# A change to a kernel

A Trainium2 kernel in Tile for eight cores. Each change is traced through the code before it is run; then its result is given, and at the end why.

## The inputs

From the reference program:

~~~python
kernel_name = 'mk_adj_resnorm_d2_adj_r2_9dc927'
~~~

The reference program's inputs, by name, type and shape, before any split over the cores:

~~~text
x: bfloat16 [4096, 128]
adj: bfloat16 [4096, 4096]
L0_gnn_gat_W: bfloat16 [3, 128, 128]
L0_gnn_gat_a: bfloat16 [3, 256, 1]
L0_gnn_edge_Wih: bfloat16 [384, 128]
L0_gnn_edge_Whh: bfloat16 [384, 128]
L0_gnn_edge_bih: bfloat16 [384]
L0_gnn_edge_bhh: bfloat16 [384]
L0_gnn_node_Wih: bfloat16 [384, 128]
L0_gnn_node_Whh: bfloat16 [384, 128]
L0_gnn_node_bih: bfloat16 [384]
L0_gnn_node_bhh: bfloat16 [384]
L1_gnn_W: bfloat16 [128, 128]
~~~

## The kernel

This version passes the check below.

~~~python
from contextlib import ExitStack
import concourse.bass as bass
from bass_rust import RuntimeValue
from concourse import mybir
from concourse.masks import make_identity
BF = mybir.dt.bfloat16
F32 = mybir.dt.float32
ALU = mybir.AluOpType
AF = mybir.ActivationFunctionType
AX = mybir.AxisListType
PSUM = bass.MemoryType.PSUM
N, H, NH = 4096, 128, 3
RPC = N // 8
NT = RPC // 128
NJ = N // 128
KW = 32
HK = NH * KW
STEP = 64.0
SIG = 11.0
SHIFT = 34.74771391695638
FLOOR = 2.1e-14
TWO66 = float(2 ** 66)
EPS = 1e-5
SPAN = (KW - 1) * STEP + 56.0
MASKED = -9e15
def plan_tiles(n_y, n_p):
    ys = [int((k + 0.3) * (NJ - 4) / n_y) for k in range(n_y)]
    rest = [j for j in range(NJ) if j not in ys]
    gap = (len(rest) - 5) / n_p
    pls = [rest[1 + int(k * gap)] for k in range(n_p)]
    kinds = {j: "Y" if j in ys else ("P" if j in pls else "S") for j in range(NJ)}
    lat = 0.15
    act, dve, pool, pe = 0.3, 2.4, 0.0, 3.0
    steps = []
    e_q = list(rest)
    t_ready, bank_free = [], [1.0] * NH
    l_q = list(ys)
    y_q = []
    m_s, m_p = [], []
    es_free, ep_free = [0.0] * 3, [0.0] * 3
    left = NJ * NH
    while left:
        cand = []
        if e_q:
            j = e_q[0]
            fr = ep_free if kinds[j] == "P" else es_free
            if fr:
                cand.append((max(act, fr[0]), 0, "E", j))
        if m_p:
            cand.append((max(pool, m_p[0][0]), 1, "MP", m_p[0][1]))
        dv = []
        if m_s:
            dv.append((max(dve, m_s[0][0]), 0, "MS", m_s[0][1]))
        if y_q:
            dv.append((max(dve, y_q[0][0]), 0 if len(m_s) < 2 else 1, "Y", y_q[0][1]))
        if dv:
            dv.sort(key=lambda c: (c[0], c[1] if c[2] == "Y" else 0.5))
            cand.append((dv[0][0], 2, dv[0][2], dv[0][3]))
        pv = []
        if l_q and len(bank_free) == NH:
            pv.append((max(pe, bank_free[-1]), 0, "L", l_q[0]))
        if t_ready:
            t_ready.sort()
            pv.append((max(pe, t_ready[0][0]), 1, "N", t_ready[0][1]))
        if pv:
            pv.sort(key=lambda c: (c[0], c[1]))
            cand.append((pv[0][0], 3, pv[0][2], pv[0][3]))
        cand.sort(key=lambda c: (c[0], c[1]))
        t, _, k, v = cand[0]
        if k == "E":
            e_q.pop(0)
            (ep_free if kinds[v] == "P" else es_free).pop(0)
            for h in range(NH):
                steps.append(("E", v, h))
            act = t + 3 * 0.571
            (m_p if kinds[v] == "P" else m_s).append((act + lat, v))
        elif k == "MP":
            m_p.pop(0)
            steps.append(("M", v, 0))
            pool = t + 3.05
            ep_free.append(pool + lat)
            t_ready += [(pool + lat, (v, h)) for h in range(NH)]
        elif k == "MS":
            m_s.pop(0)
            steps.append(("M", v, 0))
            dve = t + 0.87
            es_free.append(dve + lat)
            t_ready += [(dve + lat, (v, h)) for h in range(NH)]
        elif k == "Y":
            y_q.pop(0)
            steps.append(("Y",) + v)
            dve = t + 0.602
            bank_free.append(dve + lat)
            t_ready.append((dve + lat, v))
        elif k == "L":
            l_q.pop(0)
            bank_free.clear()
            steps.append(("L", v, 0))
            pe = t + 0.38
            y_q += [(pe + lat, (v, h)) for h in range(NH)]
        else:
            t_ready.pop(0)
            steps.append(("N",) + v)
            pe = t + 0.265
            left -= 1
    return kinds, steps
def input_shard_spec():
    return {}
def kernel(tc, ins, outs):
    nc = tc.nc
    out = outs[0]
    adj, x = ins["adj"], ins["x"]
    pid = nc.partition_id()
    groups = [list(range(8))]
    kinds, steps = plan_tiles(12, 10)
    with ExitStack() as ctx:
        cst = ctx.enter_context(tc.tile_pool(name="cst", bufs=1))
        big = ctx.enter_context(tc.tile_pool(name="big", bufs=1))
        ps = ctx.enter_context(tc.tile_pool(name="ps", bufs=1, space=PSUM))
        ctx.enter_context(tc.manual_schedule())
        ph1 = ExitStack()
        natp = ph1.enter_context(tc.tile_pool(name="natp", bufs=1))
        def bank(b, nm, shape=(128, RPC), dt=F32):
            return ps.tile(list(shape), dt, tag=f"b{b}", name=nm)
        xb = [big.tile([128, 4, 128], BF, name=f"xb{r}") for r in range(8)]
        nat = [natp.tile([128, NT, 512], BF, name=f"nat{r}") for r in range(8)]
        def load_x(r, eng):
            blk = (pid + r) % 8
            eng.dma_start(out=xb[r][:], in_=x[bass.ds(blk * 512, 512), :].rearrange("(p t) h -> p t h", t=4))
        def load_adj(r, eng):
            blk = (pid + r) % 8
            return eng.dma_start(out=nat[r][:], in_=adj[bass.ds(pid * RPC, RPC), bass.ds(blk * 512, 512)].rearrange("(p t) c -> p t c", t=NT))
        rows = cst.tile([18, 128], BF, name="rows")
        gw = cst.tile([128, NH, 128], BF, name="gw")
        wn = cst.tile([128, 13, 128], BF, name="wn")
        epst = cst.tile([128, 1], F32, name="epst")
        scr = cst.tile([128, 1], F32, name="scr")
        load_x(0, nc.sync)
        load_adj(0, nc.sync)
        load_adj(1, nc.sync)
        load_x(1, nc.sync)
        load_adj(2, nc.sync)
        load_adj(3, nc.sync)
        nc.scalar.dma_start(out=rows[0:6, :], in_=ins["L0_gnn_gat_a"][:, :, :].rearrange("h (s f) o -> (h s) (f o)", s=2))
        nc.scalar.dma_start(out=gw[:], in_=ins["L0_gnn_gat_W"][:, :, :].rearrange("h k m -> k h m"))
        nc.vector.memset(epst[:], EPS)
        nc.scalar.activation(scr[:], epst[:], AF.Sign)
        for k, nm in enumerate(["edge_bih", "edge_bhh", "node_bih", "node_bhh"]):
            nc.scalar.dma_start(out=rows[6 + 3 * k:9 + 3 * k, :], in_=ins["L0_gnn_" + nm][:].rearrange("(g f) -> g f", g=3))
        idb = cst.tile([128, 128], BF, name="idb")
        idf = cst.tile([128, 128], F32, name="idf")
        nid = cst.tile([128, 128], BF, name="nid")
        kst = cst.tile([128, KW], F32, name="kst")
        ckp = cst.tile([128, KW], F32, name="ckp")
        onesb = cst.tile([128, 1], BF, name="onesb")
        make_identity(nc, idb[:])
        nc.gpsimd.iota(kst[:], [[1, KW]], base=0, channel_multiplier=0, allow_small_or_imprecise_dtypes=True)
        nc.vector.tensor_copy(idf[:], idb[:])
        nc.vector.tensor_scalar(nid[:], idb[:], -1.0, 1.0, ALU.mult, ALU.add)
        nc.vector.memset(onesb[:], 1.0)
        nc.vector.tensor_scalar(ckp[:], kst[:], STEP, SHIFT, ALU.mult, ALU.add)
        idv = idb[0:HK, 0:HK].rearrange("p (h k) -> p h k", h=NH)
        Dm = cst.tile([HK, NH, KW], BF, name="Dm")
        nc.gpsimd.memset(Dm[:], 0.0)
        nc.gpsimd.tensor_copy(Dm[:, :, 1:KW], idv[:, :, 0:KW - 1])
        nc.gpsimd.tensor_tensor(Dm[:, :, 0:KW - 1], Dm[:, :, 0:KW - 1], idv[:, :, 0:KW - 1], ALU.subtract)
        pk0 = cst.tile([HK, 1], F32, name="pk0")
        k31 = cst.tile([HK, 1], F32, name="k31")
        neg1 = cst.tile([HK, 1], F32, name="neg1")
        nc.vector.memset(neg1[:], -1.0)
        nc.vector.tensor_reduce(pk0[:], idv[:, :, 0], AX.X, ALU.add)
        nc.vector.tensor_reduce(k31[:], idv[:, :, KW - 1], AX.X, ALU.add)
        nc.vector.tensor_scalar(k31[:], k31[:], -1.0, 1.0, ALU.mult, ALU.add)
        hmk = cst.tile([HK, NH], F32, name="hmk")
        nc.gpsimd.memset(hmk[:], 0.0)
        for h in range(NH):
            nc.gpsimd.memset(hmk[32 * h:32 * h + 32, h:h + 1], 1.0)
        hmb = cst.tile([HK, NH], BF, name="hmb")
        nc.gpsimd.tensor_scalar(hmb[:], hmk[:], k31[:], None, ALU.mult)
        colp = bank(0, "colp", (128, 1024), BF)
        nc.tensor.transpose(colp[:, 0:6], rows[0:6, :], idb[0:6, 0:6])
        gwp = bank(2, "gwp", (128, 1024), BF)
        for h in range(NH):
            nc.tensor.transpose(gwp[:, h * 128:(h + 1) * 128], gw[:, h, :], idb[:])
        xtp = bank(1, "xtp", (128, 1024), BF)
        for t in range(4):
            nc.tensor.transpose(xtp[:, t * 128:(t + 1) * 128], xb[0][:, t, :], idb[:])
        acol = cst.tile([128, 6], BF, name="acol")
        nc.vector.tensor_copy(acol[:], colp[:, 0:6])
        gwT = cst.tile([128, NH, 128], BF, name="gwT")
        nc.vector.tensor_copy(gwT[:].rearrange("p a b -> p (a b)"), gwp[:, 0:384])
        xT = cst.tile([128, 512], BF, name="xT")
        nc.scalar.copy(xT[:], xtp[:, 0:512])
        wap = bank(3, "wap", (128, 6))
        for h in range(NH):
            nc.tensor.matmul(wap[:, 2 * h:2 * h + 2], lhsT=gwT[:, h, :], rhs=acol[:, 2 * h:2 * h + 2], start=True, stop=True)
        wab = cst.tile([128, 2, 6], BF, name="wab")
        nc.vector.tensor_copy(wab[:, 0, :], wap[:])
        nc.vector.tensor_tensor(wab[:, 1, :], wap[:], wab[:, 0, :], ALU.subtract)
        up = bank(4, "up", (128, NT, 12))
        for t in range(NT):
            nc.tensor.matmul(up[:, t, :], lhsT=xT[:, t * 128:(t + 1) * 128], rhs=wab[:].rearrange("p a b -> p (a b)"), start=True, stop=True)
        u32 = cst.tile([128, NT, 6], F32, name="u32")
        uo = cst.tile([128, NT, 2, 6], BF, name="uo")
        nc.vector.tensor_reduce(u32[:], up[:].rearrange("p t (a s) -> p t s a", a=2), AX.X, ALU.add)
        nc.vector.tensor_copy(uo[:, :, 0, :], u32[:])
        u_last = nc.vector.tensor_tensor(uo[:, :, 1, :], u32[:], uo[:, :, 0, :], ALU.subtract)
        ub_all = cst.tile([128, 16, NT * 12], BF, name="ub_all")
        with tc.collective(replica_groups=groups, shared_outs=[ub_all[:]], sems=1) as cc:
            (recv,) = cc.sems
            src = uo[:].rearrange("p t a b -> p (t a b)")
            inc = cc.remote_dma_broadcast_einops(ub_all[:, 0:8, :], src, remote_sem=recv, repeat="R p f -> S p R f")
            inc += cc.remote_dma_broadcast_einops(ub_all[:, 8:16, :], src, remote_sem=recv, repeat="R p f -> S p R f")
            cc.wait_inc(recv, inc, acquire=[ub_all[:]])
        ub = cst.tile([128, NJ, 12], BF, name="ub")
        for r in range(4, 8):
            d = load_adj(r, nc.sync)
            if r == 4:
                tc.add_manual_dep(d.ins, u_last.ins.name, mybir.DependencyInfo(mybir.DependencyClass.Sync, mybir.DependencyReason.DATA), reason="keep the queue short until u is sent")
        for r in range(2, 8):
            load_x(r, nc.sync)
        for k, nm in enumerate(["edge_Wih", "edge_Whh", "node_Wih", "node_Whh"]):
            nc.sync.dma_start(out=wn[:, 3 * k:3 * k + 3, :], in_=ins["L0_gnn_" + nm][:, :].rearrange("(p g) f -> p g f", g=3))
        nc.sync.dma_start(out=wn[:, 12, :], in_=ins["L1_gnn_W"][:, :])
        At = [big.tile([128, 2, RPC], BF, name=f"At{q}") for q in range(NJ // 2)]
        Pt = [natp.tile([128, 2, RPC], BF, name=f"Pt{q}") for q in range(NJ // 2)]
        mn = cst.tile([128, NJ // 2], F32, name="mn")
        def At_(jt):
            return At[jt // 2][:, jt % 2, :]
        def Pt_(jt):
            return Pt[jt // 2][:, jt % 2, :]
        dnm = cst.tile([128, NT, 128], F32, name="dnm")
        dn = cst.tile([128, NT], F32, name="dn")
        dnp1 = cst.tile([128, NT], F32, name="dnp1")
        dnh = cst.tile([128, NT], BF, name="dnh")
        pu = bank(5, "pu", (128, NT, 12))
        def gather_u(r):
            for jj in range(4):
                jt = 4 * r + jj
                for t in range(NT):
                    nc.tensor.matmul(pu[:, t, :], lhsT=Pt_(jt)[:, t * 128:(t + 1) * 128], rhs=ub[:, jt, :], start=(jt == 0 and t == 0), stop=(jt == NJ - 1), skip_group_check=True)
        nsp = bank(4, "nsp")
        def gather_x(j0, j1):
            for jt in range(j0, j1):
                nc.tensor.matmul(nsp[:], lhsT=xb[jt // 4][:, jt % 4, :], rhs=At_(jt), start=(jt == 0), stop=(jt == NJ - 1))
        for r in range(8):
            natv = nat[r][:].rearrange("p t (q s) -> p t s q", s=4)
            if r == 0:
                for t in range(NT):
                    sq = natv[:, t, t, :]
                    nc.vector.tensor_tensor(dnm[:, t, :], sq, idb[:], ALU.mult)
                    nc.vector.tensor_tensor(sq, sq, nid[:], ALU.mult)
            for s in range(2):
                q = 2 * r + s
                tp = bank(q % 4, f"atp{q}", (128, 2, 512), BF)
                for b in range(2):
                    for t in range(NT):
                        nc.tensor.transpose(tp[:, b, t * 128:(t + 1) * 128], natv[:, t, 2 * s + b, :], idb[:])
                nc.vector.tensor_scalar(At[q][:], tp[:], 1.0, None, ALU.mult, ALU.min, accum_out=mn[:, q:q + 1])
                if q % 2 == 0 or q % 4 == 1:
                    nc.scalar.activation(Pt[q][:], tp[:], AF.Sign)
                else:
                    nc.vector.tensor_scalar(Pt[q][:], At[q][:], 0.0, None, ALU.is_gt)
            if r == 1:
                nc.vector.tensor_copy(ub[:].rearrange("p j c -> p (j c)"), ub_all[:].rearrange("p a b -> p (a b)")[:, bass.ds(pid * (NT * 12), NJ * 12)])
            if r == 3:
                nc.vector.tensor_reduce(dn[:], dnm[:], AX.X, ALU.add)
                nc.vector.tensor_scalar(dnp1[:], dn[:], 1.0, None, ALU.add)
                nc.vector.tensor_copy(dnh[:], dn[:])
            if 2 <= r < 7:
                gather_u(r - 2)
            if r == 7:
                gather_u(5)
                gather_u(6)
            if 3 <= r < 7:
                gather_x(2 * r - 6, 2 * r - 4)
        gather_u(7)
        e_own = cst.tile([128, NT, 4], F32, name="e_own")
        etmp = cst.tile([128, NT, NH], F32, name="etmp")
        mn1 = cst.tile([128, 1], F32, name="mn1")
        nc.vector.tensor_reduce(mn1[:], mn[:], AX.X, ALU.min)
        nc.vector.tensor_scalar(e_own[:, :, 3:4].rearrange("p t c -> p (t c)"), mn1[:].to_broadcast([128, NT]), 0.0, -1e30, ALU.is_lt, ALU.mult)
        nc.vector.tensor_reduce(etmp[:], pu[:].rearrange("p t (a h s) -> p s t h a", a=2, s=2)[:, 0], AX.X, ALU.add)
        nc.vector.scalar_tensor_tensor(e_own[:, :, 0:NH], etmp[:], 0.2, etmp[:], ALU.mult, ALU.max)
        e_all = cst.tile([128, 16, NT * 4], F32, name="e_all")
        with tc.collective(replica_groups=groups, shared_outs=[e_all[:]], sems=1) as cc:
            (recv,) = cc.sems
            src = e_own[:].rearrange("p t s -> p (t s)")
            inc = cc.remote_dma_broadcast_einops(e_all[:, 0:8, :], src, remote_sem=recv, repeat="R p f -> S p R f")
            inc += cc.remote_dma_broadcast_einops(e_all[:, 8:16, :], src, remote_sem=recv, repeat="R p f -> S p R f")
            cc.wait_inc(recv, inc, acquire=[e_all[:]])
        wT = cst.tile([128, 13, 128], BF, name="wT")
        for k in range(4):
            tp = bank((6, 1, 3, 7)[k], f"wtp{k}", (128, 1024), BF)
            for g in range(3):
                nc.tensor.transpose(tp[:, g * 128:(g + 1) * 128], wn[:, 3 * k + g, :], idb[:])
            if k == 0:
                nc.tensor.transpose(tp[:, 384:512], wn[:, 12, :], idb[:])
            nc.vector.tensor_copy(wT[:, 3 * k:3 * k + 3, :].rearrange("f a b -> f (a b)").rearrange("f (p g) -> f g p", g=3), tp[:, 0:384].rearrange("f (g p) -> f g p", g=3))
            if k == 0:
                nc.scalar.copy(wT[:, 12, :], tp[:, 384:512])
        gather_x(8, 14)
        mp = bank(2, "mp", (128, 1024), BF)
        nc.tensor.transpose(mp[:, 512:530], rows[:], idb[0:18, 0:18])
        for t in range(NT):
            nc.tensor.transpose(mp[:, t * 128:(t + 1) * 128], dnh[:, t:t + 1].to_broadcast([128, 128]), idb[:])
        bia = cst.tile([128, 12], F32, name="bia")
        nc.scalar.copy(bia[:], mp[:, 518:530])
        dnb = cst.tile([128, RPC], BF, name="dnb")
        nc.scalar.copy(dnb[:], mp[:, 0:512])
        brz = cst.tile([128, 2, 2], F32, name="brz")
        for g in range(2):
            nc.gpsimd.tensor_tensor(brz[:, g, :], bia[:, 6 * g:6 * g + 2], bia[:, 6 * g + 3:6 * g + 5], ALU.add)
        efl = e_all[:].rearrange("p a b -> p (a b)")
        em1 = cst.tile([128, NH + 1], F32, name="em1")
        emx = cst.tile([128, NH], F32, name="emx")
        nc.vector.tensor_reduce(em1[:, 0:NH], efl[:, 0:128].rearrange("p (j h) -> p h j", h=4)[:, 0:NH], AX.X, ALU.max)
        emp = bank(0, "emp", (128, 4, 128))
        for h in range(NH):
            nc.tensor.transpose(emp[:, h, :], em1[:, h:h + 1].to_broadcast([128, 128]), idf[:])
        hnp = bank(1, "hnp")
        nc.tensor.matmul(hnp[:], lhsT=wT[:, 11, :], rhs=xT[:], start=True, stop=True)
        hep = bank(3, "hep")
        nc.tensor.matmul(hep[:], lhsT=wT[:, 5, :], rhs=xT[:], start=True, stop=True)
        hn = cst.tile([128, RPC], BF, name="hn")
        he = cst.tile([128, RPC], BF, name="he")
        nc.scalar.activation(hn[:], hnp[:], AF.Identity, bias=bia[:, 11:12])
        nc.scalar.activation(he[:], hep[:], AF.Identity, bias=bia[:, 5:6])
        wgi = cst.tile([128, NH, 3, 128], BF, name="wgi")
        wgps = []
        for h in range(NH):
            wp = bank((2, 6, 7)[h], f"wgp{h}", (128, 384))
            nc.tensor.matmul(wp[:], lhsT=gwT[:, h, :], rhs=wT[:, 6:9, :].rearrange("p a b -> p (a b)"), start=True, stop=True)
            wgps.append(wp)
        nc.scalar.copy(wgi[:, 1].rearrange("p a b -> p (a b)"), wgps[1][:])
        gather_x(14, 22)
        dg = cst.tile([128, NT, 128], BF, name="dg")
        ej = cst.tile([128, NJ, 4], F32, name="ej")
        nc.vector.tensor_copy(ej[:].rearrange("p a b -> p (a b)"), efl[:, bass.ds(pid * (NT * 4), 8 * NT * 4)])
        nc.vector.tensor_reduce(emx[:], emp[:, 0:NH, :], AX.X, ALU.max)
        epj = ej[:, :, 0:NH]
        xe = cst.tile([128, NJ, NH], F32, name="xe")
        nc.vector.tensor_tensor(xe[:], epj, emx[:].unsqueeze(1).to_broadcast([128, NJ, NH]), ALU.subtract)
        sw = bank(6, "sw", (HK, RPC))
        wpool = ph1.enter_context(tc.tile_pool(name="wpool", bufs=4))
        wTy, args, wws, wtps = {}, {}, {}, {}
        CH = [(0, 2), (2, 4)] + [(4 * c, 4 * c + 4) for c in range(1, 8)]
        nC = len(CH)
        def w_arg(c):
            j0, j1 = CH[c]
            n = (j1 - j0) * NH
            arg = args[c] = wpool.tile([128, 4 * NH, KW], F32, tag="arg", name=f"arg{c}")
            xec = xe[:, j0:j1, :].rearrange("p j h -> p (j h)")
            nc.vector.tensor_tensor(arg[:, 0:n], xec.unsqueeze(2).to_broadcast([128, n, KW]), ckp[:].unsqueeze(1).to_broadcast([128, n, KW]), ALU.add)
            nc.vector.tensor_scalar(arg[:, 0:n], arg[:, 0:n], SHIFT, None, ALU.min)
        def w_exp(c):
            n = (CH[c][1] - CH[c][0]) * HK
            ww = wws[c] = wpool.tile([128, 4, HK], BF, tag="ww", name=f"ww{c}")
            nc.scalar.activation(ww[:].rearrange("p j k -> p (j k)")[:, 0:n], args[c][:].rearrange("p j k -> p (j k)")[:, 0:n], AF.Exp)
        def w_mm(c):
            j0, j1 = CH[c]
            yj = [jt for jt in range(j0, j1) if kinds[jt] == "Y"]
            if yj:
                wtps[c] = bank((3, 5)[c % 2], f"wyp{c}", (128, 1024), BF)
            for jt in range(j0, j1):
                nc.tensor.matmul(sw[:], lhsT=wws[c][:, jt - j0, :], rhs=Pt_(jt), start=(jt == 0), stop=(jt == NJ - 1))
            for k, jt in enumerate(yj):
                nc.tensor.transpose(wtps[c][0:HK, k * 128:(k + 1) * 128], wws[c][:, jt - j0, :], idb[:])
        def w_tab(c):
            j0, j1 = CH[c]
            yj = [jt for jt in range(j0, j1) if kinds[jt] == "Y"]
            if yj:
                wT4 = big.tile([HK, len(yj), 128], BF, name=f"wT4_{c}")
                nc.scalar.activation(wT4[:].rearrange("p a b -> p (a b)"), wtps[c][0:HK, 0:len(yj) * 128], AF.Copy, scale=1.0 / TWO66)
                for k, jt in enumerate(yj):
                    wTy[jt] = wT4[:, k, :]
        flg = cst.tile([128, 1], mybir.dt.int32, name="flg")
        def range_flag():
            lo = cst.tile([128, 1], F32, name="lo")
            hi = cst.tile([128, 1], F32, name="hi")
            nc.vector.tensor_reduce(em1[:, NH:NH + 1], efl[:, 0:128], AX.X, ALU.min)
            nc.tensor.transpose(emp[:, NH, :], em1[:, NH:NH + 1].to_broadcast([128, 128]), idf[:])
            nc.vector.tensor_reduce(hi[:], emx[:], AX.X, ALU.max)
            nc.vector.tensor_reduce(lo[:], emp[:, NH, :], AX.X, ALU.min)
            nc.vector.tensor_scalar(flg[:], hi[:], lo[:], SPAN, ALU.subtract, ALU.is_gt)
        for c in range(nC + 2):
            if c < nC:
                w_arg(c)
                w_exp(c)
                w_mm(c)
                if c == 3:
                    range_flag()
            if c in (1, 2):
                nc.scalar.copy(wgi[:, 2 * (c - 1)].rearrange("p a b -> p (a b)"), wgps[2 * (c - 1)][:])
            if c >= 2:
                w_tab(c - 2)
        eb = cst.tile([128, NJ, NH], F32, name="eb")
        nc.vector.tensor_scalar(eb[:], xe[:], SIG, None, ALU.subtract)
        gather_x(22, 24)
        nsT = cst.tile([128, RPC], BF, name="nsT")
        ind = cst.tile([HK, RPC], BF, name="ind")
        nc.vector.tensor_scalar(ind[:], sw[:], FLOOR, None, ALU.is_le)
        nc.scalar.activation(scr[:], epst[:], AF.Sigmoid)
        kr = bank(5, "kr", (128, 2, NT, NH))
        for t in range(NT):
            nc.tensor.matmul(kr[:, 0, t, :], lhsT=ind[:, t * 128:(t + 1) * 128], rhs=hmb[:], start=True, stop=True)
        ohp = bank(7, "ohp", (HK, RPC))
        nc.tensor.matmul(ohp[:], lhsT=Dm[:].rearrange("p h k -> p (h k)"), rhs=ind[:], start=True, stop=True)
        krb = cst.tile([128, NT, NH], BF, name="krb")
        nc.vector.tensor_copy(krb[:], kr[:, 0])
        l01 = bank(0, "l01", (128, 2, RPC), BF)
        l2 = bank(1, "l2", (128, RPC), BF)
        lsb = [l01[:, 0, :], l01[:, 1, :], l2[:]]
        for h in range(NH):
            for t in range(NT):
                nc.tensor.transpose(lsb[h][:, t * 128:(t + 1) * 128], krb[:, t, h:h + 1].to_broadcast([128, 128]), idb[:])
        gather_x(24, 28)
        OH = cst.tile([HK, RPC], BF, name="OH")
        nc.vector.tensor_scalar(OH[:], ohp[:], pk0[:], None, ALU.add)
        S1 = cst.tile([HK, RPC], F32, name="S1")
        nc.vector.scalar_tensor_tensor(S1[:], sw[:], 1e-14, OH[:], ALU.max, ALU.mult)
        ph1.close()
        late = ctx.enter_context(tc.tile_pool(name="late", bufs=1))
        ph2 = ExitStack()
        wk = ph2.enter_context(tc.tile_pool(name="wk", bufs=1))
        flr = nc.alloc_registers("unsafe")
        def load_flag(*engines):
            for reg in flr.handles:
                if reg.engine in engines:
                    nc.reg_load(reg, flg[0:1, 0:1])
        load_flag(mybir.EngineType.Pool, mybir.EngineType.SP)
        srow = kr[:, 1]
        for t in range(NT):
            nc.tensor.matmul(srow[:, t, :], lhsT=S1[:, t * 128:(t + 1) * 128], rhs=hmk[:], start=True, stop=True)
        rS = cst.tile([128, NT, NH], F32, name="rS")
        rH = cst.tile([128, NT, NH], BF, name="rH")
        rL = cst.tile([128, NT, NH], BF, name="rL")
        def inv_steps(n):
            if n == 0:
                nc.vector.tensor_scalar(rS[:], srow, NH / TWO66, None, ALU.mult)
            elif n == 1:
                nc.vector.reciprocal(rS[:], rS[:])
            elif n == 2:
                nc.vector.tensor_copy(rH[:], rS[:])
            elif n == 3:
                nc.vector.tensor_tensor(rL[:], rS[:], rH[:], ALU.subtract)
        na = [bank(3 + h, f"na{h}") for h in range(NH)]
        nyb = nE = 0
        Ts, Es = {}, {}
        cnt = {}
        nN = {h: 0 for h in range(NH)}
        depth = {"TS": 4, "TY": 4, "TP": 3, "ES": 3, "EP": 3}
        yps = {}
        YB = (2, 6, 7)
        rSb = late.tile([128, NH, RPC], F32, name="rSb")
        def slot(cls, nm):
            i = cnt.get(cls, 0)
            cnt[cls] = i + 1
            return wk.tile([128, NH, RPC], BF, tag=f"{cls}{i % depth[cls]}", name=f"{cls}_{nm}")
        er = cst.tile([128, RPC], BF, name="er")
        ez = cst.tile([128, RPC], BF, name="ez")
        en = cst.tile([128, RPC], BF, name="en")
        ed = cst.tile([128, RPC], BF, name="ed")
        dE = cst.tile([128, RPC], BF, name="dE")
        nDV = nL = 0
        nEt = sum(1 for k, _, _ in steps if k == "E")
        tail_dv = None
        egate = {}
        def edge_gates():
            pr, pz = bank(YB[0], "epr"), bank(YB[1], "epz")
            for k, pp in ((0, pr), (1, pz)):
                nc.tensor.matmul(pp[:], lhsT=wT[:, 3 + k, :], rhs=xT[:], start=True, stop=False)
                nc.tensor.matmul(pp[:], lhsT=wT[:, k, :], rhs=nsT[:], start=False, stop=True)
            pi = bank(0, "epi")
            nc.tensor.matmul(pi[:], lhsT=wT[:, 2, :], rhs=nsT[:], start=True, stop=False)
            nc.scalar.activation(er[:], pr[:], AF.Sigmoid, bias=brz[:, 0, 0:1])
            nc.scalar.activation(ez[:], pz[:], AF.Sigmoid, bias=brz[:, 0, 1:2])
            rb = [bank(b, f"rb{h}") for h, b in enumerate((1, YB[2], YB[0]))]
            for h in range(NH):
                for t in range(NT):
                    for m, rr in enumerate((rH, rL)):
                        nc.tensor.matmul(rb[h][:, t * 128:(t + 1) * 128], lhsT=rr[:, t, h:h + 1].to_broadcast([128, 128]), rhs=idb[:], start=(t == 0 and m == 0), stop=(m == 1), skip_group_check=True)
            for h in range(NH):
                nc.scalar.copy(rSb[:, h, :], rb[h][:])
            return pi
        nLt = sum(1 for k, _, _ in steps if k == "L")
        nYt = NH * nLt
        nY = 0
        for kd, jt, h in steps:
            if kd == "E":
                if h == 0:
                    Es[jt] = slot("E" + kinds[jt], jt)
                nc.scalar.activation(Es[jt][:, h, :], lsb[h], AF.Sigmoid, bias=eb[:, jt, h:h + 1], scale=STEP)
                nE += 1
            elif kd == "L":
                for hh in range(NH):
                    yps[jt, hh] = bank(YB[hh], f"y{jt}_{hh}")
                for hh in range(NH):
                    nc.tensor.matmul(yps[jt, hh][:], lhsT=wTy[jt][32 * hh:32 * hh + 32, :], rhs=OH[32 * hh:32 * hh + 32, :], start=True, stop=True)
                nL += 1
                if nL == 1:
                    gather_x(28, NJ)
                    nc.scalar.copy(nsT[:], nsp[:])
            elif kd == "Y":
                if h == 0:
                    Ts[jt] = slot("TY", jt)
                nc.vector.tensor_tensor(Ts[jt][:, h, :], yps[jt, h][:], At_(jt), ALU.mult)
            elif kd == "M":
                Ts[jt] = slot("T" + kinds[jt], jt)
                eng = nc.gpsimd if kinds[jt] == "P" else nc.vector
                eng.tensor_tensor(Ts[jt][:], Es[jt][:], At_(jt).unsqueeze(1).to_broadcast([128, NH, RPC]), ALU.mult)
            else:
                nc.tensor.matmul(na[h][:], lhsT=xb[jt // 4][:, jt % 4, :], rhs=Ts[jt][:, h, :], start=(nN[h] == 0), stop=(nN[h] == NJ - 1))
                nN[h] += 1
            nY += kd == "Y"
            if tail_dv is None and nE == nEt and nY == nYt:
                pi = edge_gates()
                tail_dv = nDV
            if kd == "Y" or (kd == "M" and kinds[jt] == "S"):
                inv_steps(nDV)
                nDV += 1
                if nDV == 12:
                    load_flag(mybir.EngineType.PE, mybir.EngineType.DVE)
                if tail_dv is not None and nDV == tail_dv + 2:
                    nc.vector.tensor_tensor(ed[:], he[:], er[:], ALU.mult)
                    nc.tensor.matmul(pi[:], lhsT=idb[:], rhs=ed[:], start=False, stop=True)
                    nc.scalar.activation(en[:], pi[:], AF.Tanh, bias=bia[:, 2:3])
        nab = cst.tile([128, NH, RPC], BF, name="nab")
        for t in range(NT):
            nc.gpsimd.tensor_scalar(dg[:, t, :], idb[:], dnp1[:, t:t + 1], None, ALU.mult)
        for h in range(NH):
            nc.vector.tensor_tensor(nab[:, h, :], na[h][:], rSb[:, h, :], ALU.mult)
        ph2.close()
        def exact():
            with tc.tile_pool(name="ex1", bufs=1) as sp:
                eS = sp.tile([128, NJ, 6], F32, name="eS")
                ubs = sp.tile([128, NJ, 6, 2], BF, name="ubs")
                ubv = ub[:].rearrange("p j (c s) -> p j c s", s=2)
                for s in range(2):
                    nc.vector.tensor_copy(ubs[:, :, :, s], ubv[:, :, :, 1 - s])
                with tc.tile_pool(name="ex2", bufs=1) as sq, tc.For_i(0, 8, 1) as i:
                    blk = (pid + i) % 8
                    full = sq.tile([128, 8, NT, 512], BF, name="full")
                    for r in range(8):
                        nc.sync.dma_start(out=full[:, r], in_=adj[bass.ds(blk * 512, 512), bass.ds(((pid + r) % 8) * 512, 512)].rearrange("(p t) c -> p t c", t=NT))
                    fv = full[:].rearrange("p r t (q s) -> p r t s q", s=4)
                    for t in range(NT):
                        sqr_ = fv[:, bass.ds(i, 1), t, t, :].rearrange("p a q -> p (a q)")
                        nc.vector.tensor_tensor(sqr_, sqr_, nid[:], ALU.mult)
                    pe = bank(5, "xpe", (128, NT, 12))
                    for jt in range(NJ):
                        tp = bank(jt % 2, f"xtp{jt}", (128, RPC), BF)
                        for t in range(NT):
                            nc.tensor.transpose(tp[:, t * 128:(t + 1) * 128], fv[:, jt // 4, t, jt % 4, :], idb[:])
                        pm = sq.tile([128, 2, RPC], BF, tag=f"pm{jt % 2}", name=f"pm{jt}")
                        nc.vector.tensor_scalar(pm[:, 0], tp[:], 0.0, None, ALU.is_gt)
                        nc.vector.tensor_scalar(pm[:, 1], tp[:], 0.0, None, ALU.is_lt)
                        for t in range(NT):
                            for m, uu in enumerate((ub[:, jt, :], ubs[:, jt].rearrange("p c s -> p (c s)"))):
                                nc.tensor.matmul(pe[:, t, :], lhsT=pm[:, m, t * 128:(t + 1) * 128], rhs=uu, start=(jt == 0 and t == 0 and m == 0), stop=(jt == NJ - 1 and m == 1), skip_group_check=True)
                    et = sq.tile([128, NT, 6], F32, name="et")
                    nc.vector.tensor_reduce(et[:], pe[:].rearrange("p t (a s) -> p t s a", a=2), AX.X, ALU.add)
                    nc.vector.scalar_tensor_tensor(eS[:, bass.ds(i * NT, NT), :], et[:], 0.2, et[:], ALU.mult, ALU.max)
                for h in range(NH):
                    with tc.tile_pool(name=f"ex3_{h}", bufs=1) as sq:
                        EB = [sq.tile([128, NJ, 128], F32, name=f"EB{h}_{s}") for s in range(2)]
                        for s in range(2):
                            for c in range(8):
                                bp = bank(c % 2, f"xbp{h}_{s}_{c}", (128, 4, 128))
                                for k in range(4):
                                    nc.tensor.transpose(bp[:, k, :], eS[:, 4 * c + k, 2 * h + s:2 * h + s + 1].to_broadcast([128, 128]), idf[:])
                                nc.vector.tensor_copy(EB[s][:, 4 * c:4 * c + 4, :], bp[:])
                        for t in range(NT):
                            Ar = sq.tile([128, 8, 512], BF, tag="Ar", name=f"Ar{h}_{t}")
                            for r in range(8):
                                nc.sync.dma_start(out=Ar[:, r, :], in_=adj[bass.ds(pid * RPC, RPC), bass.ds(((pid + r) % 8) * 512, 512)].rearrange("(p t) c -> p t c", t=NT)[:, t, :])
                            av = Ar[:].rearrange("p r (q s) -> p r s q", s=4)
                            dgn = av[:, 0, t, :]
                            nc.vector.tensor_tensor(dgn, dgn, nid[:], ALU.mult)
                            V = sq.tile([128, NJ, 128], F32, tag="V", name=f"V{h}_{t}")
                            for r in range(8):
                                js = slice(4 * r, 4 * r + 4)
                                V2 = sq.tile([128, 4, 128], F32, tag="V2", name=f"V2{h}_{t}_{r}")
                                nc.vector.scalar_tensor_tensor(V[:, js], av[:, r], 0.0, EB[0][:, js], ALU.is_gt, ALU.mult)
                                nc.vector.scalar_tensor_tensor(V2[:], av[:, r], 0.0, EB[1][:, js], ALU.is_lt, ALU.mult)
                                nc.vector.tensor_tensor(V[:, js], V[:, js], V2[:], ALU.add)
                                nc.vector.tensor_scalar(V2[:], av[:, r], 0.0, MASKED, ALU.is_equal, ALU.mult)
                                nc.vector.tensor_tensor(V[:, js], V[:, js], V2[:], ALU.add)
                            mx = sq.tile([128, 1], F32, tag="mx", name=f"mx{h}_{t}")
                            sm = sq.tile([128, 1], F32, tag="sm", name=f"sm{h}_{t}")
                            Vf = V[:].rearrange("p a b -> p (a b)")
                            nc.vector.tensor_reduce(mx[:], Vf, AX.X, ALU.max, negate=True)
                            nc.scalar.activation(Vf, Vf, AF.Exp, bias=mx[:], accum_out=sm[:])
                            nc.vector.tensor_scalar(sm[:], sm[:], float(NH), None, ALU.mult)
                            nc.vector.reciprocal(sm[:], sm[:])
                            nm = sq.tile([128, NJ, 128], BF, tag="nm", name=f"nm{h}_{t}")
                            for r in range(8):
                                js = slice(4 * r, 4 * r + 4)
                                nc.vector.scalar_tensor_tensor(nm[:, js], V[:, js], sm[:], av[:, r], ALU.mult, ALU.mult)
                            ac = bank(5, f"xac{h}_{t}", (128, 128))
                            for c in range(8):
                                tp = bank(c % 2, f"xtq{h}_{t}_{c}", (128, 4, 128), BF)
                                for k in range(4):
                                    nc.tensor.transpose(tp[:, k, :], nm[:, 4 * c + k, :], idb[:])
                                nt_ = sq.tile([128, 4, 128], BF, tag=f"nt{c % 2}", name=f"nt{h}_{t}_{c}")
                                nc.vector.tensor_copy(nt_[:], tp[:])
                                for k in range(4):
                                    nc.tensor.matmul(ac[:], lhsT=xb[c][:, k, :], rhs=nt_[:, k, :], start=(c == 0 and k == 0), stop=(c == 7 and k == 3))
                            nc.vector.tensor_copy(nab[:, h, t * 128:(t + 1) * 128], ac[:])
        def finish_layers(tl):
            pr, pi, pz = bank(YB[1], "npr"), bank(0, "npi"), bank(3, "npz")
            rsp = bank(YB[0], "rsp", (128, NT))
            def row_sums(j0, j1):
                for jt in range(j0, j1):
                    for t in range(NT):
                        nc.tensor.matmul(rsp[:, t:t + 1], lhsT=At_(jt)[:, t * 128:(t + 1) * 128], rhs=onesb[:], start=(jt == 0 and t == 0), stop=(jt == NJ - 1), skip_group_check=True)
            nc.tensor.matmul(pr[:], lhsT=wT[:, 9, :], rhs=xT[:], start=True, stop=False)
            for h in range(NH):
                row_sums(3 * h, 3 * h + 3)
                nc.tensor.matmul(pr[:], lhsT=wgi[:, h, 0, :], rhs=nab[:, h, :], start=False, stop=(h == NH - 1))
                nc.tensor.matmul(pi[:], lhsT=wgi[:, h, 2, :], rhs=nab[:, h, :], start=(h == 0), stop=False)
            nc.tensor.matmul(pz[:], lhsT=wT[:, 10, :], rhs=xT[:], start=True, stop=False)
            for h in range(NH):
                nc.tensor.matmul(pz[:], lhsT=wgi[:, h, 1, :], rhs=nab[:, h, :], start=False, stop=(h == NH - 1))
            nr = tl.tile([128, RPC], BF, name="nr")
            nz = tl.tile([128, RPC], BF, name="nz")
            nn = tl.tile([128, RPC], BF, name="nn")
            nd = tl.tile([128, RPC], BF, name="nd")
            A1 = tl.tile([128, RPC], BF, name="A1")
            B1 = tl.tile([128, RPC], BF, name="B1")
            T1 = tl.tile([128, RPC], BF, name="T1")
            nc.scalar.activation(nr[:], pr[:], AF.Sigmoid, bias=brz[:, 1, 0:1])
            nc.scalar.activation(nz[:], pz[:], AF.Sigmoid, bias=brz[:, 1, 1:2])
            nc.vector.tensor_tensor(dE[:], xT[:], en[:], ALU.subtract)
            nc.vector.tensor_tensor(dE[:], dE[:], ez[:], ALU.mult)
            nc.vector.tensor_tensor(dE[:], dE[:], en[:], ALU.add)
            nc.vector.tensor_tensor(nd[:], nr[:], hn[:], ALU.mult)
            nc.tensor.matmul(pi[:], lhsT=idb[:], rhs=nd[:], start=False, stop=True)
            nc.scalar.activation(nn[:], pi[:], AF.Tanh, bias=bia[:, 8:9])
            nc.vector.tensor_tensor(dE[:], dE[:], dnb[:], ALU.mult)
            nc.vector.tensor_tensor(nz[:], nz[:], dnb[:], ALU.mult)
            nc.vector.tensor_tensor(B1[:], dnb[:], nz[:], ALU.subtract)
            nc.vector.tensor_tensor(A1[:], nz[:], xT[:], ALU.mult)
            vps = [bank(b, f"vp{b}", (128, 2, 128)) for b in (4, 5)]
            def vp(t):
                return vps[t // 2][:, t % 2, :]
            parts = [xT, dE, A1, T1]
            def vpart(m, t):
                nc.tensor.matmul(vp(t), lhsT=parts[m][:, t * 128:(t + 1) * 128], rhs=idb[:], start=(m == 0 and t % 2 == 0), stop=(m == 3), skip_group_check=True)
            for m in range(2):
                for t in range(NT):
                    vpart(m, t)
            row_sums(9, 22)
            for t in range(NT):
                vpart(2, t)
            nc.vector.tensor_tensor(T1[:], B1[:], nn[:], ALU.mult)
            for t in range(NT):
                vpart(3, t)
            row_sums(22, NJ)
            def stats(v, ts, nm):
                st = tl.tile([128, NT, 6], F32, name="st" + nm)
                mv = tl.tile([128, NT, 2], F32, name="mv" + nm)
                for t in ts:
                    nc.vector.bn_stats(st[:, t, :], v(t))
                for t in ts:
                    nc.vector.bn_aggr(mv[:, t, :], st[:, t, :])
                return mv
            mv = stats(vp, range(NT), "a")
            rinv = tl.tile([128, NT], F32, name="rinv")
            rsum = tl.tile([128, NT], F32, name="rsum")
            rs = tl.tile([128, NT], F32, name="rs")
            dis = tl.tile([128, NT], F32, name="dis")
            sqr = tl.tile([128, NT], F32, name="sqr")
            rsd = tl.tile([128, NT], F32, name="rsd")
            nbi = tl.tile([128, NT], F32, name="nbi")
            rsx = tl.tile([128, NT], F32, name="rsx")
            d2 = tl.tile([128, NT], F32, name="d2")
            nc.scalar.activation(rs[:].unsqueeze(2), mv[:, :, 1:2], AF.Sqrt, bias=epst[:])
            nc.vector.reciprocal(rs[:], rs[:])
            nc.vector.tensor_tensor(rsum[:], rsp[:], dnp1[:], ALU.add)
            nc.scalar.sqrt(sqr[:], rsum[:])
            nc.vector.reciprocal(dis[:], sqr[:])
            nc.vector.tensor_tensor(rsd[:], rs[:], dis[:], ALU.mult)
            nc.vector.scalar_tensor_tensor(nbi[:].unsqueeze(2), mv[:, :, 0:1], -1.0, rsd[:].unsqueeze(2), ALU.mult, ALU.mult)
            y = [tl.tile([128, 2, 128], BF, name=f"y_{f}") for f in range(2)]
            xd = tl.tile([128, NT, 128], F32, name="xd")
            def y_dve(t):
                nc.vector.tensor_scalar(y[t // 2][:, t % 2, :], vp(t), mv[:, t, 0:1], rsd[:, t:t + 1], ALU.subtract, ALU.mult)
            def y_act(t):
                nc.scalar.activation(y[t // 2][:, t % 2, :], vp(t), AF.Identity, bias=nbi[:, t:t + 1], scale=rsd[:, t:t + 1])
            y_dve(0)
            y_act(2)
            y_dve(1)
            y_act(3)
            yall = [tl.tile([128, 8, 256], BF, name=f"yall{f}") for f in range(2)]
            with tc.collective(replica_groups=groups, shared_outs=[yall[0][:], yall[1][:]], sems=2) as cc:
                incs = [cc.remote_dma_broadcast_einops(yall[f][:], y[f][:].rearrange("p t f -> p (t f)"), remote_sem=cc.sems[f], repeat="R p f -> S p R f") for f in range(2)]
                for f in range(2):
                    cc.wait_inc(cc.sems[f], incs[f], acquire=[yall[f][:]])
            nc.vector.tensor_tensor(rsx[:], rs[:], sqr[:], ALU.mult)
            nc.vector.tensor_tensor(d2[:], dis[:], dis[:], ALU.mult)
            for t in range(NT):
                nc.vector.tensor_scalar(xd[:, t, :], vp(t), mv[:, t, 0:1], rsx[:, t:t + 1], ALU.subtract, ALU.mult)
            oall = [tl.tile([128, 8, 128], BF, name=f"oall{t}") for t in range(NT)]
            osb = [tl.tile([128, 128], BF, name=f"o{t}") for t in range(NT)]
            u = tl.tile([128, NT, 128], F32, name="u")
            zb = tl.tile([128, RPC], BF, name="zb")
            rs2 = tl.tile([128, NT], F32, name="rs2")
            vs = tl.tile([128, NT], F32, name="vs")
            outv = out[:, :].rearrange("(r p t) f -> p r t f", r=8, t=NT)
            wrm = bank(3, "wrm")
            zps = [bank((1, YB[2], 0, YB[0])[t], f"zp{t}", (128, 128)) for t in range(NT)]
            ops = {}
            def l1_own(t):
                cols = slice(128 * t, 128 * t + 128)
                nc.tensor.matmul(zps[t][:], lhsT=y[t // 2][:, t % 2, :], rhs=dg[:, t, :], start=True, stop=False)
                for jt in range(4):
                    nc.tensor.matmul(zps[t][:], lhsT=y[jt // 2][:, jt % 2, :], rhs=At_(jt)[:, cols], start=False, stop=False)
            def l1_rest(t, gs):
                cols = slice(128 * t, 128 * t + 128)
                for g in gs:
                    yfl = yall[g][:].rearrange("p a b -> p (a b)")
                    for r in range(1, 8):
                        blk = (pid + r) % 8
                        for k in range(2):
                            jt = 4 * r + 2 * g + k
                            nc.tensor.matmul(zps[t][:], lhsT=yfl[:, bass.ds(blk * 256 + k * 128, 128)], rhs=At_(jt)[:, cols], start=False, stop=(jt == NJ - 1))
            def l1_lin(t):
                ops[t] = bank((YB[1], 3, 4, 5)[t], f"op{t}", (128, 128))
                nc.tensor.matmul(ops[t][:], lhsT=zb[:, t * 128:(t + 1) * 128], rhs=wT[:, 12, :], start=True, stop=True)
            def l1_norm(t):
                st = tl.tile([128, 6], F32, name=f"stb{t}")
                mv2 = tl.tile([128, 2], F32, name=f"mvb{t}")
                c = slice(t, t + 1)
                nc.vector.scalar_tensor_tensor(u[:, t, :], ops[t][:], 0.0, xd[:, t, :], ALU.max, ALU.add)
                nc.vector.bn_stats(st[:], u[:, t, :])
                nc.vector.bn_aggr(mv2[:], st[:])
                nc.scalar.activation(rs2[:, c], mv2[:, 1:2], AF.Sqrt, bias=epst[:], scale=d2[:, c])
                nc.vector.reciprocal(rs2[:, c], rs2[:, c])
                nc.vector.tensor_tensor(rs2[:, c], rs2[:, c], dis[:, c], ALU.mult)
                nc.vector.tensor_scalar(osb[t][:], u[:, t, :], mv2[:, 0:1], rs2[:, c], ALU.subtract, ALU.mult)
            for k in range(4):
                nc.tensor.matmul(wrm[:], lhsT=idb[:], rhs=At_(k), start=True, stop=True)
            for t in range(NT):
                l1_own(t)
            for k in range(4):
                nc.tensor.matmul(wrm[:], lhsT=idb[:], rhs=At_(k), start=True, stop=True)
            for t in range(NT):
                l1_rest(t, (0,))
                if t > 0:
                    l1_lin(t - 1)
                l1_rest(t, (1,))
                nc.scalar.copy(zb[:, t * 128:(t + 1) * 128], zps[t][:])
                if t > 0:
                    l1_norm(t - 1)
            l1_lin(NT - 1)
            l1_norm(NT - 1)
            with tc.collective(replica_groups=groups, shared_outs=[o_[:] for o_ in oall], sems=4) as cc:
                incs = [cc.remote_dma_broadcast_einops(oall[t][:], osb[t][:], remote_sem=cc.sems[t], repeat="R p f -> S p R f") for t in range(NT)]
                for t in range(NT):
                    cc.wait_inc(cc.sems[t], incs[t], acquire=[oall[t][:]])
                for t in range(NT):
                    nc.sync.dma_start(out=outv[:, :, t, :], in_=oall[t][:])
        load_flag(mybir.EngineType.Activation)
        unsafe = RuntimeValue.of_register_unchecked(flr, min_val=0, max_val=1)
        with tc.If(unsafe > 0, preferred_fallthrough_block=False) as cmp:
            exact()
            with tc.tile_pool(name="tlx", bufs=1) as tl:
                finish_layers(tl)
        with cmp.Else():
            with tc.tile_pool(name="tln", bufs=1) as tl:
                finish_layers(tl)
~~~

## The check

Each version is built for the chip and then run in the instruction-level simulator with its race detector on. The run must end, and the outputs must be finite and agree with the reference within bounds. A version can fail by a data race, a semaphore race, a deadlock, NaN or inf, wrong values, a read of memory that it has not written, or a refusal by the build. The simulator fills memory that was never written with NaN and refuses most reads of bytes that still belong to an earlier tile. Tile gives a tile its slot at its first write; tiles of one tag take their slots in the order in which the code first writes them, while other ready work may be reordered; a deadlock over slots is found when the kernel is built.

## Change 1, to the kernel above

~~~diff
--- before.py
+++ after.py
@@ -1,6 +1,6 @@
 from contextlib import ExitStack
 import concourse.bass as bass
-from bass_rust import RuntimeValue
+from concourse.expressions import RuntimeValue
 from concourse import mybir
 from concourse.masks import make_identity
 BF = mybir.dt.bfloat16
@@ -312,16 +312,19 @@
         for g in range(2):
             nc.gpsimd.tensor_tensor(brz[:, g, :], bia[:, 6 * g:6 * g + 2], bia[:, 6 * g + 3:6 * g + 5], ALU.add)
         efl = e_all[:].rearrange("p a b -> p (a b)")
-        em1 = cst.tile([128, NH + 1], F32, name="em1")
+        em1 = cst.tile([128, NH], F32, name="em1")
+        em2 = cst.tile([128, 1], F32, name="em2")
         emx = cst.tile([128, NH], F32, name="emx")
-        nc.vector.tensor_reduce(em1[:, 0:NH], efl[:, 0:128].rearrange("p (j h) -> p h j", h=4)[:, 0:NH], AX.X, ALU.max)
-        emp = bank(0, "emp", (128, 4, 128))
+        nc.vector.tensor_reduce(em1[:], efl[:, 0:128].rearrange("p (j h) -> p h j", h=4)[:, 0:NH], AX.X, ALU.max)
+        emp = bank(0, "emp", (128, NH, 128))
         for h in range(NH):
             nc.tensor.transpose(emp[:, h, :], em1[:, h:h + 1].to_broadcast([128, 128]), idf[:])
         hnp = bank(1, "hnp")
         nc.tensor.matmul(hnp[:], lhsT=wT[:, 11, :], rhs=xT[:], start=True, stop=True)
         hep = bank(3, "hep")
         nc.tensor.matmul(hep[:], lhsT=wT[:, 5, :], rhs=xT[:], start=True, stop=True)
+        emq = bank(5, "emq", (128, 128))
+        nc.tensor.transpose(emq[:], em2[:].to_broadcast([128, 128]), idf[:])
         hn = cst.tile([128, RPC], BF, name="hn")
         he = cst.tile([128, RPC], BF, name="he")
         nc.scalar.activation(hn[:], hnp[:], AF.Identity, bias=bia[:, 11:12])
@@ -337,7 +340,8 @@
         dg = cst.tile([128, NT, 128], BF, name="dg")
         ej = cst.tile([128, NJ, 4], F32, name="ej")
         nc.vector.tensor_copy(ej[:].rearrange("p a b -> p (a b)"), efl[:, bass.ds(pid * (NT * 4), 8 * NT * 4)])
-        nc.vector.tensor_reduce(emx[:], emp[:, 0:NH, :], AX.X, ALU.max)
+        nc.vector.tensor_reduce(em2[:], efl[:, 0:128], AX.X, ALU.min)
+        nc.vector.tensor_reduce(emx[:], emp[:], AX.X, ALU.max)
         epj = ej[:, :, 0:NH]
         xe = cst.tile([128, NJ, NH], F32, name="xe")
         nc.vector.tensor_tensor(xe[:], epj, emx[:].unsqueeze(1).to_broadcast([128, NJ, NH]), ALU.subtract)
@@ -378,17 +382,15 @@
         def range_flag():
             lo = cst.tile([128, 1], F32, name="lo")
             hi = cst.tile([128, 1], F32, name="hi")
-            nc.vector.tensor_reduce(em1[:, NH:NH + 1], efl[:, 0:128], AX.X, ALU.min)
-            nc.tensor.transpose(emp[:, NH, :], em1[:, NH:NH + 1].to_broadcast([128, 128]), idf[:])
             nc.vector.tensor_reduce(hi[:], emx[:], AX.X, ALU.max)
-            nc.vector.tensor_reduce(lo[:], emp[:, NH, :], AX.X, ALU.min)
+            nc.vector.tensor_reduce(lo[:], emq[:], AX.X, ALU.min)
             nc.vector.tensor_scalar(flg[:], hi[:], lo[:], SPAN, ALU.subtract, ALU.is_gt)
         for c in range(nC + 2):
             if c < nC:
                 w_arg(c)
                 w_exp(c)
                 w_mm(c)
-                if c == 3:
+                if c == 1:
                     range_flag()
             if c in (1, 2):
                 nc.scalar.copy(wgi[:, 2 * (c - 1)].rearrange("p a b -> p (a b)"), wgps[2 * (c - 1)][:])
~~~

### Trace

1. The diff, hunk by hunk.
 - Import: `RuntimeValue` comes from `concourse.expressions` instead of `bass_rust`.
 - `em1` shrinks from [128, 4] to [128, 3]; a new `em2` [128, 1] F32 sits in `cst` under its own tag.
 - `emp` (bank 0) shrinks from (128, 4, 128) to (128, 3, 128).
 - New `emq` (128, 128) F32 under tag `b5`, with a PE transpose of `em2` into it after the `hep` matmul.
 - A new DVE min-reduce writes `em2` just before the `emx` reduce, which now reads all of `emp`.
 - `range_flag` loses its min-reduce and its transpose; `lo` now reads `emq`.
 - `range_flag` is called at c == 1 instead of c == 3.

2. Import. The name is used once, in `RuntimeValue.of_register_unchecked(flr, min_val=0, max_val=1)`. No printed line shows what `concourse.expressions` exports, so nothing is concluded from this hunk.

3. `em1` and `emp`. Does any index still reach the removed column 3? The loop `for h in range(NH)` reads `em1[:, h:h + 1]` for h = 0, 1, 2 and writes `emp[:, 0..2, :]`. The old uses `em1[:, NH:NH + 1]` and `emp[:, NH, :]` are both deleted from `range_flag`. The DVE reduce of `emp[:]` over X gives 128 x 3, matching `emx`. `emp` covers 3 * 128 * 4 = 1536 bytes, inside a 2 KiB bank. Shapes agree.

4. Bank 5 occupancy before `emq`. The earlier tile of tag `b5` is `pu`, last written by `gather_u(7)` and last read by the DVE reduce into `etmp`. That reduce is traced before the `e_all` collective, and `em1` itself comes from `e_all`. The first `emq` write therefore waits on the release of `pu`, which depends on work traced earlier. `emq` is 512 bytes of F32, so one bank holds it.

5. Bank 5 after `emq`. The next `b5` tile is `wyp{c}` for odd c holding a Y tile. `ys` is int((k + 0.3) * 28 / 12): 0, 3, 5, 7, 10, 12, 14, 17, 19, 21, 24, 26. Chunk c = 1 is `CH[1]` = (2, 4) and contains 3, so `wyp1` takes `b5`. `w_mm(1)` is traced before `range_flag()` in the same trip, so the `wyp1` transpose on PE must wait for the `lo` reduce on DVE, which is later in the text.
 Is that a cycle? DVE at that point runs `w_arg(0)`, `w_arg(1)`, `hi`, `lo`. `w_arg(0)` and `w_arg(1)` need `xe` and `ckp`; `hi` needs `emx`; `lo` needs `emq`, whose PE transpose comes well before `w_mm(1)`. None needs `wyp1`. PE stalls at the `wyp1` transpose until `lo` is done, then continues. The same shape occurs at trip c = 3: `w_mm(3)` opens `wyp3` on bank 5 before `w_tab(1)` on ACT reads `wyp1`, and ACT reaches `w_tab(1)` after `w_exp(3)` without needing `wyp3`. No cycle is found, and c = 8, the last chunk, uses bank 3.

6. `range_flag` moved to c == 1. `flg` is first read by `load_flag(Pool, SP)` after `ph1.close()`, far below. Writing it two trips earlier only lengthens the distance. `hi` and `lo` are written before the `flg` instruction uses them.

7. Operands of the new instructions. The transpose of `em2[:].to_broadcast([128, 128])` against `idf` has the same F32 form as the `em1` transposes and writes F32 to PSUM. The min-reduce takes a [128, 128] SBUF slice of `efl` to a [128, 1] output, legal on DVE. The `lo` reduce has one PSUM input and an SBUF output. The operands are legal.

8. Who writes `em2` before its first read? The lines mentioning `em2`, in text order, are:
 - `em2 = cst.tile([128, 1], F32, name="em2")`, which allocates a name and writes nothing;
 - `nc.tensor.transpose(emq[:], em2[:].to_broadcast([128, 128]), idf[:])`, a read;
 - `nc.vector.tensor_reduce(em2[:], efl[:, 0:128], AX.X, ALU.min)`, the only write, placed after `gather_x(14, 22)` and the `ej` copy.
 The sole read precedes the sole write.

9. Could tracking turn the pair round, so that the transpose waits for the reduce? Dependencies are recorded per traced instruction from the tile's access history. When the transpose is traced, the history of `em2` is empty, so no read-after-write edge exists. When the reduce is traced, the history holds a read, so the edge is write-after-read: the reduce waits for the transpose. The recorded order is thus the wrong one on every schedule, and reordering of ready work cannot undo it.
 The Trainium skill's overview page says the engines run in parallel and synchronize only through semaphores; the semaphore here would hold the reduce behind the transpose, never the reverse.

10. Consequence. The transpose reads 128 x 1 F32 values in a tile with no bytes written, and with the slot given only at first write, not even a place given to it. In memory, those bytes are the NaN fill or leftovers of something else. Downstream `emq` would feed `lo`, then `flg`, then the branch. The read itself comes first. In the old text the min-reduce stood directly before its transpose, so that order was held; removing the pair from `range_flag` removed it.

11. Could another failure precede it? A race on `em2` is unlikely, because the write-after-read pair is ordered. A slot cycle on `b5` was looked for in step 5 and not found. A build that stumbles over reading a tile with no slot is possible, though no printed line states that behaviour.

12. Weighing. The certain fault is the read of `em2` ahead of its only write. The forecast is a refused read of never-written memory, with a build-time stop or NaN as lesser alternatives.

Verdict before the run: it reads memory that it has not written, or goes out of bounds (chance of passing: 4 in 100).

### Result

The version produced NaN or inf.

~~~text
concourse.bass_interp.WorkerFailure: Worker process crashed during simulation: 1 (exit code 1), 2 (exit code 1), 3 (exit code 1), 4 (exit code 1), 5 (exit code 1), 6 (exit code 1), 7 (exit code 1), 8 (exit code 1)
Worker 1 raised bass_rust.NonfiniteError: emq_670 has 16384 nan elements, 100%
(The other workers' errors are in this exception's `raised`, and on stderr.)
~~~

## Trying a fix

Steps 8 to 10 found it: the transpose reads unwritten `em2`. Its NaN fill makes all 128 x 128 = 16384 elements of `emq_670` NaN on worker 1. The min-reduce must be traced before the transpose; beside the `em1` reduce its input `efl` is already available.

~~~diff
--- before.py
+++ after.py
@@ -317,4 +317,5 @@
         emx = cst.tile([128, NH], F32, name="emx")
         nc.vector.tensor_reduce(em1[:], efl[:, 0:128].rearrange("p (j h) -> p h j", h=4)[:, 0:NH], AX.X, ALU.max)
+        nc.vector.tensor_reduce(em2[:], efl[:, 0:128], AX.X, ALU.min)
         emp = bank(0, "emp", (128, NH, 128))
         for h in range(NH):
@@ -341,5 +342,4 @@
         ej = cst.tile([128, NJ, 4], F32, name="ej")
         nc.vector.tensor_copy(ej[:].rearrange("p a b -> p (a b)"), efl[:, bass.ds(pid * (NT * 4), 8 * NT * 4)])
-        nc.vector.tensor_reduce(em2[:], efl[:, 0:128], AX.X, ALU.min)
         nc.vector.tensor_reduce(emx[:], emp[:], AX.X, ALU.max)
         epj = ej[:, :, 0:NH]
~~~

The transpose now has a read-after-write edge on the `em2` reduce, so `emq` holds finite values and `lo` is their minimum. No tile is added. The remaining risk is bank 5: `wyp1` must wait for the `lo` reduce, traced after it. DVE reaches that reduce without `wyp1`, and the failing version was already built with the same bank order, so a deadlock is unlikely. Chance of passing: 92 in 100.

The patched version passed the check.

The run confirms that `emq` is finite and that bank 5 builds and runs in this order; the patched version was not run on a chip. The patch cures the fault and keeps the early `emq` transpose, the new import and `c == 1`. It adds no wait beyond the one that the transpose needs. The check does not show whether the branch taken on a wide input was exercised.

## Why change 1 failed

Deciding rule, from the check's text and the order of the code: memory that was never written is NaN, and in straight code a read of a tile gets data only from a write traced before it. Before change 1 the min-reduce into `em1[:, NH:NH + 1]` stood directly before its transpose in `range_flag`, which gave that transpose its read-after-write edge.

On a chip the code shows harm too (not run): stale SBUF bytes would reach `lo`, then `flg`, then `tc.If(unsafe > 0, ...)`, so the guard would choose an arm from bytes unrelated to the input, and an input wider than `SPAN` could skip `exact()`.

The trace in hindsight. The trace had the right fault, but the symptom it put first, a refused read, was not the one seen: NaN was what step 12 ranked as a lesser alternative. By the check's text the simulator fills never-written memory with NaN and refuses most reads of bytes that still belong to an earlier tile, and a read of memory that it has not written is listed as a failure too. Steps 8 and 9 decided it.

Step 5 is false at "c = 8, the last chunk, uses bank 3". `CH[8]` is (28, 32) and the largest Y tile is 26, so chunk 8 opens no `wyp` bank. Chunk 7, (24, 28), is the last with Y tiles (24 and 26) and uses bank 5.

Step 10's "not even a place given to it" was a guess; the build went through and the read returned NaN. Step 2 left the import open; the patched version keeps it, along with `c == 1` and `emq` in bank 5, and passes, which settles those doubts for the check.

To carry over. When a change splits a value into a new tile and hoists its consumer, list every line naming that tile and confirm that its write stands before its first read in traced order.
